# Final aggregation: the last row tile computed, summed and measured in two column blocks

A Trainium2 kernel in raw Bass, reviewed for correctness before it was run.

## The reference

~~~python
import numpy as np
import jax
import jax.numpy as jnp
def _softmax(x, axis=-1):
    return jax.nn.softmax(x, axis=axis)
def _gelu(x):
    return jax.nn.gelu(x, approximate=True)
def _silu(x):
    return jax.nn.silu(x)
def _sigmoid(x):
    return jax.nn.sigmoid(x)
def _layernorm(x, axis=-1, eps=1e-05):
    m = jnp.mean(x, axis=axis, keepdims=True)
    v = jnp.var(x, axis=axis, keepdims=True)
    return (x - m) / jnp.sqrt(v + eps)
def _scatter_add(tgt, idx, src, axis=0):
    return tgt.at[idx].add(src)
def _segment_sum(src, seg, n):
    return jax.ops.segment_sum(src, seg, n)
kernel_name = 'mk_adj_resnorm_d4_adj_r2_aa1e63'
def setup_inputs(seed: int=0):
    np.random.seed(seed)
    _w = jnp.asarray
    def _rec_inputs():
        import jax
        import jax.numpy as jnp
        _gk = jax.random.key(seed)
        x = -0.0002928 + 1 * jax.random.normal(jax.random.fold_in(_gk, 1), (2048, 256), jnp.float32)
        _w = (1.0 + jnp.arange(2048, dtype=jnp.float32)) ** (-0.5)
        _w = _w / _w.mean()
        _pij = jnp.clip(0.000976562 * _w[:, None] * _w[None, :], 0.0, 1.0)
        _a = jax.random.uniform(jax.random.fold_in(_gk, 2), (2048, 2048)) < _pij
        _af = _a.astype(jnp.float32)
        adj = _af
        return (x, adj)
    x, adj = _rec_inputs()
    def _L0_gnn_setup():
        import jax, jax.numpy as jnp
        import numpy as np
        N = 4096
        D_IN = 256
        HEADS = 8
        DPH = 256 // HEADS
        EDGE_P = 0.01
        key = jax.random.key(seed)
        k1, k2, k3 = jax.random.split(key, 3)
        H = jax.random.normal(k1, (N, D_IN), dtype=jnp.float32)
        adj = (jax.random.uniform(k2, (N, N)) < EDGE_P).astype(jnp.float32)
        limit = float(np.sqrt(6.0 / (D_IN + DPH)))
        W = jax.random.uniform(k3, (HEADS, D_IN, DPH), jnp.float32, -limit, limit)
        b = jnp.zeros((HEADS, DPH), jnp.float32)
        return {'H': H, 'adj': adj, 'W': W, 'b': b}
    _L0_gnn_all = _L0_gnn_setup()
    _L0_gnn_in = {k: v for k, v in _L0_gnn_all.items() if k in ('W', 'b')}
    del _L0_gnn_all
    def _L1_gnn_setup():
        import jax, jax.numpy as jnp
        import numpy as np
        N_HEADS = 4
        N_HIDDEN = 256
        SLOPE = 0.01
        NEG = -1000000000.0
        key = jax.random.key(seed)
        k1, k2, k3, k4 = jax.random.split(key, 4)
        N, F_IN = (4096, 256)
        h = jax.random.normal(k1, (N, F_IN), dtype=jnp.float32)
        W = jax.random.normal(k2, (F_IN, N_HIDDEN * N_HEADS), dtype=jnp.float32) * 0.05
        a = jax.random.normal(k3, (N_HEADS, 2 * N_HIDDEN, 1), dtype=jnp.float32) * 0.05
        adj_mat = jnp.where(jax.random.uniform(k4, (N, N)) < 0.01, 0.0, NEG).astype(jnp.float32)
        return {'h': h, 'adj_mat': adj_mat, 'W': W, 'a': a}
    _L1_gnn_all = _L1_gnn_setup()
    _L1_gnn_in = {k: v for k, v in _L1_gnn_all.items() if k in ('W', 'a')}
    del _L1_gnn_all
    def _L2_gnn_setup():
        import jax, jax.numpy as jnp
        import numpy as np
        N = 4096
        D = 256
        H = 256
        def _graph_conv(feats, adj, W, b):
            agg = adj @ feats
            cat = jnp.concatenate([feats, agg], axis=-1)
            return jax.nn.relu(jnp.einsum('nd,df->nf', cat, W) + b)
        key = jax.random.key(seed)
        k1, k2, k3, k4 = jax.random.split(key, 4)
        x = jax.random.normal(k1, (N, D), dtype=jnp.float32)
        adj = jax.random.uniform(k2, (N, N), dtype=jnp.float32)
        adj = adj / jnp.sum(adj, axis=-1, keepdims=True)
        lim1 = float(np.sqrt(6.0 / (2 * D + H)))
        lim2 = float(np.sqrt(6.0 / (2 * H + H)))
        W1 = jax.random.uniform(k3, (2 * D, H), dtype=jnp.float32, minval=-lim1, maxval=lim1)
        W2 = jax.random.uniform(k4, (2 * H, H), dtype=jnp.float32, minval=-lim2, maxval=lim2)
        b1 = jnp.zeros((H,), dtype=jnp.float32)
        b2 = jnp.zeros((H,), dtype=jnp.float32)
        return {'x': x, 'adj': adj, 'W1': W1, 'b1': b1, 'W2': W2, 'b2': b2}
    _L2_gnn_all = _L2_gnn_setup()
    _L2_gnn_in = {k: v for k, v in _L2_gnn_all.items() if k in ('W1', 'b1', 'W2', 'b2')}
    del _L2_gnn_all
    def _L3_gnn_setup():
        import jax, jax.numpy as jnp
        import numpy as np
        N = 4096
        IN_F = 256
        OUT_F = 256
        key = jax.random.key(seed)
        k1, k2, k3 = jax.random.split(key, 3)
        x = jax.random.normal(k1, (N, IN_F), dtype=jnp.float32)
        adj = jax.random.uniform(k2, (N, N), dtype=jnp.float32)
        W = jax.random.normal(k3, (IN_F, OUT_F), dtype=jnp.float32) * 0.1
        return {'x': x, 'adj': adj, 'W': W}
    _L3_gnn_all = _L3_gnn_setup()
    _L3_gnn_in = {k: v for k, v in _L3_gnn_all.items() if k in ('W',)}
    del _L3_gnn_all
    return {'x': x, 'adj': adj, 'L0_gnn_W': _L0_gnn_in['W'], 'L0_gnn_b': _L0_gnn_in['b'], 'L1_gnn_W': _L1_gnn_in['W'], 'L1_gnn_a': _L1_gnn_in['a'], 'L2_gnn_W1': _L2_gnn_in['W1'], 'L2_gnn_b1': _L2_gnn_in['b1'], 'L2_gnn_W2': _L2_gnn_in['W2'], 'L2_gnn_b2': _L2_gnn_in['b2'], 'L3_gnn_W': _L3_gnn_in['W']}
def reference(x, adj, L0_gnn_W, L0_gnn_b, L1_gnn_W, L1_gnn_a, L2_gnn_W1, L2_gnn_b1, L2_gnn_W2, L2_gnn_b2, L3_gnn_W):
    import jax
    import jax.numpy as jnp
    def _L0_gnn_ref(H, adj, W, b):
        import jax, jax.numpy as jnp
        import numpy as np
        N = 4096
        D_IN = 256
        HEADS = 8
        DPH = 256 // HEADS
        EDGE_P = 0.01
        H_ = jnp.einsum('nd,hde->hne', H, W)
        out = jnp.einsum('nm,hme->hne', adj, H_) + b[:, None, :]
        return jnp.transpose(out, (1, 0, 2)).reshape(H.shape[0], HEADS * DPH)
    def _L1_gnn_ref(h, adj_mat, W, a):
        import jax, jax.numpy as jnp
        import numpy as np
        N_HEADS = 4
        N_HIDDEN = 256
        SLOPE = 0.01
        NEG = -1000000000.0
        N = h.shape[0]
        ht = (h @ W).reshape(N, N_HEADS, N_HIDDEN).transpose(1, 0, 2)
        a_src = a[:, :N_HIDDEN, 0]
        a_dst = a[:, N_HIDDEN:, 0]
        src = jnp.einsum('hnd,hd->hn', ht, a_src)
        dst = jnp.einsum('hnd,hd->hn', ht, a_dst)
        e = jax.nn.leaky_relu(src[:, :, None] + dst[:, None, :], SLOPE) + adj_mat[None]
        att = jax.nn.softmax(e, axis=-1)
        h_prime = jnp.einsum('hij,hjd->hid', att, ht)
        return h_prime.mean(axis=0)
    def _L2_gnn_ref(x, adj, W1, b1, W2, b2):
        import jax, jax.numpy as jnp
        import numpy as np
        N = 4096
        D = 256
        H = 256
        def _graph_conv(feats, adj, W, b):
            agg = adj @ feats
            cat = jnp.concatenate([feats, agg], axis=-1)
            return jax.nn.relu(jnp.einsum('nd,df->nf', cat, W) + b)
        h = _graph_conv(x, adj, W1, b1)
        out = jax.nn.relu(_graph_conv(h, adj, W2, b2) + h)
        return out
    def _L3_gnn_ref(x, adj, W):
        import jax, jax.numpy as jnp
        import numpy as np
        N = 4096
        IN_F = 256
        OUT_F = 256
        n = adj.shape[0]
        adj_hat = adj + jnp.eye(n, dtype=adj.dtype)
        degree = adj_hat.sum(axis=1)
        d_inv_sqrt = degree ** (-0.5)
        adj_norm = d_inv_sqrt[:, None] * adj_hat * d_inv_sqrt[None, :]
        return jax.nn.relu(adj_norm @ x @ W)
    x = _layernorm(x + _L0_gnn_ref(x, adj, L0_gnn_W, L0_gnn_b), axis=-1)
    x = _layernorm(x + _L1_gnn_ref(x, adj, L1_gnn_W, L1_gnn_a), axis=-1)
    x = _layernorm(x + _L2_gnn_ref(x, adj, L2_gnn_W1, L2_gnn_b1, L2_gnn_W2, L2_gnn_b2), axis=-1)
    x = _layernorm(x + _L3_gnn_ref(x, adj, L3_gnn_W), axis=-1)
    return x
_drawn_inputs = setup_inputs
def setup_inputs(seed=0):
    import zlib
    import numpy as np
    out = dict(_drawn_inputs(seed))
    spreads = {'L0_gnn_b': (0.0, 0.1), 'L2_gnn_b1': (0.0, 0.1), 'L2_gnn_b2': (0.0, 0.1)}
    factors = {}
    for name, (base, spread) in spreads.items():
        noise = np.random.default_rng([zlib.crc32(name.encode()), seed]).standard_normal(out[name].shape)
        drawn = base * np.exp(spread * noise) if base else spread * noise
        out[name] = jnp.asarray(drawn.astype(out[name].dtype))
    for name, factor in factors.items():
        out[name] = (out[name] * factor).astype(out[name].dtype)
    return out
~~~

## The kernel before

This version passed the check below.

Parts that the change does not touch are left out, as marked.

~~~python
import math
from contextlib import ExitStack
import concourse.bass as bass
from concourse import mybir
def graph_stack(nc, x_in, adj_in, w0_in, b0_in, w1_in, a_in, w2a_in, b1_in, w2b_in, b2_in, w3_in, out):
    F32, F16, BF16 = mybir.dt.float32, mybir.dt.float16, mybir.dt.bfloat16
    ALU, ACT, AX = mybir.AluOpType, mybir.ActivationFunctionType, mybir.AxisListType
    P = 128
    N, D = x_in.shape
    T = N // P
    H, A2 = a_in.shape[0], a_in.shape[1]
    K2 = D // P
    KI = 2 * K2 * P
    R = 4
    CH = 2 * R * P
    BANKS = CH // P
    SLOTS = 4
    GROUPS = (N // CH) * H
    STEPS = GROUPS * T
    PW = D + 2
    WS = 64.0
    LCAP = 6 * math.log(2.0)
    SLOPE = 0.01
    EPS = 1e-5
    AHEAD = 3
    POOL_LOWS = 6
    NL = 16
    LW = N // (NL // 2)
    JH = T // 2
    FIRST_LOADS = (0, 2, 1, 3)
    FIRST_CASTS = 5
    ctx = ExitStack()
    with ctx:
        def sb(name, shape, dt):
            return ctx.enter_context(nc.sbuf_tensor(name, shape, dt))
        def sem(name):
            return ctx.enter_context(nc.semaphore(name))
        adj = sb("adj", [P, T, N], BF16)
        x = sb("x", [P, T, D], F32)
        arena = sb("arena", [P, 2 * T * H * PW // 2], F32)
        w0 = sb("w0", [P, 2, K2, D], F16)
        w1 = sb("w1", [P, 2, K2, H * D], F16)
        w2a = sb("w2a", [P, 2, K2, 2 * D], F16)
        w2b = sb("w2b", [P, 2, K2, 2 * D], F16)
        w3 = sb("w3", [P, 2, K2, D], F16)
        rho = sb("rho", [P, 2, CH], F32)
        ring_a = sb("ring_a", [P, SLOTS, CH], F32)
        ring_hl = sb("ring_hl", [P, SLOTS, 2, CH], F16)
        ident = sb("ident", [P, P], F16)
        ident_f = sb("ident_f", [P, P], F32)
        head_of = sb("head_of", [P, H], F32)
        stat = sb("stat", [P, R, 6], F32)
        mv = sb("mv", [P, R, 2], F32)
        veps = sb("veps", [P, R], F32)
        rstd = sb("rstd", [P, R], F32)
        epsv = sb("epsv", [P, 1], F32)
        capv = sb("capv", [P, 1], F32)
        y = sb("y", [P, BANKS, D], F32)
        dsel = sb("dsel", [P, H], F32)
        dcol = sb("dcol", [P, 1], F32)
        held = sb("held", [P, 1], F32)
        total = sb("total", [P, R, D], F32)
        b12 = w0[:, :, :, :].rearrange("p a k f -> p (a k f)").bitcast(F32).rearrange("p (a f) -> p a f", a=2)
        bias0 = total[:, R - 1, :]
        neghalf = sb("neghalf", [P, T], F32)
        deg = sb("deg", [P, T], F32)
        degp = sb("degp", [P, T], F32)
        dis = sb("dis", [P, T], F32)
        disw = sb("disw", [P, T], F32)
        dis2w = sb("dis2w", [P, T], F32)
        wa = sb("wa", [P, K2, 2, H], F32)
        was = sb("was", [P, 2, K2, 2, H], F16)
        sd = sb("sd", [P, 2, H, T], F32)
        dall = sd[:, 1, :, :].rearrange("p h t -> p t h")
        dmx = sb("dmx", [P, H], F32)
        dmb = sb("dmb", [P, H], F32)
        bias_g = sb("bias_g", [P, H], F32)
        bias_b = sb("bias_b", [P, H], F32)
        gam = sb("gam", [P, H, T], F32)
        shift = sb("shift", [P, H, T], F32)
        rden = sb("rden", [P, BANKS], F32)
        ps = ctx.enter_context(nc.psum_tensor("ps", [P, 8, 512], F32))
        s_dram = nc.dram_tensor("s_scratch", [H, N], F32, kind="Internal").ap()
        def part(base, words, dt, text, **kw):
            v = base[:, words[0]:words[1]]
            if dt is not F32:
                v = v.bitcast(dt)
            return v.rearrange(text, **kw) if text else v
        PSET = T * 2 * PW // 2
        pset = [part(arena, (s * PSET, (s + 1) * PSET), F16, "p (t q f) -> p t q f", t=T, q=2) for s in range(2)]
        own = part(arena, (2 * PSET, 2 * PSET + T * D), F32, "p (t f) -> p t f", t=T)
        hid = part(arena, (2 * PSET + T * D, 2 * PSET + 2 * T * D), F32, "p (t f) -> p t f", t=T)
        STAGES = 4
        SW = JH * LW
        stage = part(arena, (PSET, PSET + STAGES * SW), F32, "p (s w) -> p s w", s=STAGES)
        w1f = part(arena, (PSET + STAGES * SW, PSET + STAGES * SW + K2 * H * D), F32, "p (k h f) -> p k h f", k=K2, h=H)
        o = PSET + STAGES * SW + K2 * H * D
        w1ff = w1f.rearrange("p k h f -> p k (h f)")
        abc = part(arena, (o, o + H * A2), F32, "p (h s f) -> p h s f", h=H, s=2)
        VW = T * H * PW // 2
        val = [part(arena, (s * VW, (s + 1) * VW), F16, "p (t h f) -> p t h f", t=T, h=H) for s in range(2)]
        a_flat = ring_a[:, :, :].rearrange("p a c -> p (a c)")
        xs = part(a_flat, (0, R * D), F16, "p (s q f) -> p s q f", s=R, q=2)
        w0f = part(a_flat, (R * D, R * D + K2 * D), F32, "p (k f) -> p k f", k=K2)
        w3f = part(a_flat, (R * D + K2 * D, R * D + 2 * K2 * D), F32, "p (k f) -> p k f", k=K2)
        r_flat = rho[:, :, :].rearrange("p a c -> p (a c)")
        w2af = part(r_flat, (0, 4 * D), F32, "p (s k f) -> p k s f", s=2, k=K2)
        w2bf = part(r_flat, (4 * D, 8 * D), F32, "p (s k f) -> p k s f", s=2, k=K2)
        SROWS = H * T
        srow = r_flat[0:SROWS, 0:P]
        prod = part(a_flat, (2 * CH, 2 * CH + H * D), F32, "p (h f) -> p h f", h=H)
        xt = ring_hl[:, :, :, :].rearrange("p a b c -> p (a b c)").rearrange("p (t c) -> p t c", t=T)
        tbank = [ps[:, 4 + b, 0:KI // 2].bitcast(F16) for b in range(2)]
        ld_x = [sem(f"ld_x{i}") for i in range(R + 1)]
        ld_adj = [sem(f"ld_adj{i}") for i in range(STAGES)]
        ld_w0, ld_w3, ld_w1, ld_w2a, ld_w2b, ld_a, ld_b, ld_b12 = (sem(n) for n in (
            "ld_w0", "ld_w3", "ld_w1", "ld_w2a", "ld_w2b", "ld_a", "ld_b", "ld_b12"))
        s_cast, s_cast_act = sem("s_cast"), sem("s_cast_act")
        s_id0, s_id, s_one, s_nh = sem("s_id0"), sem("s_id"), sem("s_one"), sem("s_nh")
        s_wh, s_wl = sem("s_wh"), sem("s_wl")
        s_prod, s_wa, s_wah, s_was = sem("s_prod"), sem("s_wa"), sem("s_wah"), sem("s_was")
        s_xb = sem("s_xb")
        s_hi, s_lo = sem("s_hi"), sem("s_lo")
        s_t, s_xt = sem("s_t"), sem("s_xt")
        s_td = sem("s_td")
        s_tc = [sem(f"s_tc{i}") for i in range(2)]
        s_w, s_ph, s_c = sem("s_w"), sem("s_ph"), sem("s_c")
        s_acc, s_sum = sem("s_acc"), sem("s_sum")
        s_deg, s_degp, s_dis, s_disw = sem("s_deg"), sem("s_degp"), sem("s_dis"), sem("s_disw")
        s_u, s_v, s_h = sem("s_u"), sem("s_v"), sem("s_h")
        s_stat, s_aggr, s_ve, s_rstd, s_norm = (sem(n) for n in ("s_stat", "s_aggr", "s_ve", "s_rstd", "s_norm"))
        s_dmx, s_dmb, s_bias, s_shift, s_gam, s_ones = (sem(n) for n in (
            "s_dmx", "s_dmb", "s_bias", "s_shift", "s_gam", "s_ones"))
        s_ht, s_yh, s_yl = sem("s_ht"), sem("s_yh"), sem("s_yl")
        s_srow = sem("s_srow")
        s_idf, s_hs, s_turn, s_sr = sem("s_idf"), sem("s_hs"), sem("s_turn"), sem("s_sr")
        ld_rho = [sem(f"ld_rho{i}") for i in range(2)]
        s_dsel, s_dcol, s_cap, s_rx = sem("s_dsel"), sem("s_dcol"), sem("s_cap"), sem("s_rx")
        s_e, s_a, s_ah = sem("s_e"), sem("s_a"), sem("s_ah")
        s_al = sem("s_al")
        s_mm = sem("s_mm")
        s_z = sem("s_z")
        s_rd, s_ev, s_add = sem("s_rd"), sem("s_ev"), sem("s_add")
        s_out = sem("s_out")
        def tiles(eng, lo, hi, body):
            t = lo
            while t % R and t < hi:
                body(t, t % R)
                t += 1
            if hi - t > R:
                with eng.Fori(t // R, hi // R) as r:
                    for u in range(R):
                        body(r * R + u, u)
            else:
                for u in range(t, hi):
                    body(u, u % R)
        def groups(eng, body, after):
            body(0, 0, 0)
            with eng.Fori(0, H - 1) as c:
                body(c * 2 + 1, c, 1)
# ... lines 161 to 163 left out
        def x_loaded(t):
            return ld_x[t // R + 1 if t else 0], 16
        def cast_done(n):
            if n < FIRST_CASTS:
                return s_cast, 2 * ((FIRST_LOADS.index(n) if n < STAGES else n) + 1)
            return (s_cast, n + FIRST_CASTS + 1) if n % 2 == 0 else (s_cast_act, n - FIRST_CASTS + 2)
        def cast_of(n):
            src = stage[:, n % STAGES, :].rearrange("p (j w) -> p j w", j=JH)
            return adj[:, (n % 2) * JH:(n % 2 + 1) * JH, (n // 2) * LW:(n // 2 + 1) * LW], src
        EARLY = T - R - 1
        def by_pe(k, t):
# ... lines 175 to 184 left out
        def _(sp):
            xr = x_in.rearrange("(t p) d -> p t d", p=P)
            sp.dma_start(x[:, 0, :], xr[:, 0, :]).then_inc(ld_x[0], 16)
            for r in range(R):
                first = max(r * R, 1)
                sp.dma_start(x[:, first:(r + 1) * R, :], xr[:, first:(r + 1) * R, :]).then_inc(ld_x[r + 1], 16)
            sp.dma_start(bias0, b0_in.rearrange("(a n) -> a n", a=1).partition_broadcast(P)).then_inc(ld_b, 16)
            adj_n = adj_in.rearrange("c h p w -> (c h) p w")
# ... lines 193 to 246 left out
        LAST_BANKS = [*range(R, BANKS), *range(R)]
# ... lines 248 to 251 left out
        def _(act):
# ... lines 253 to 275 left out
            def joint(k, src, ready, between={}):
# ... lines 277 to 280 left out
                for t in range(1 + AHEAD - 1, T + AHEAD + 1):
# ... lines 282 to 287 left out
                    if t - AHEAD in between:
                        between[t - AHEAD]()
            def lagged(k, first=0):
                def one(t, u):
                    take_t(k, t, u)
                    if k != 1:
                        take_p(k, t, u)
                tiles(act, first, T, one)
            def w1_hi(kk):
                act.wait_ge(ld_w1, 16)
                ins = nc.scalar.activation(w1[:, 0, kk, :], w1ff[:, kk, :], ACT.Copy, scale=WS)
                if kk == K2 - 1:
                    ins.then_inc(s_wh, 1)
            joint(0, x, lambda e, t: e.wait_ge(*x_loaded(t)), {11: lambda: w1_hi(0), 12: lambda: w1_hi(1)})
            act.wait_ge(s_w, T)
# ... lines 303 to 323 left out
            act.wait_ge(s_wl, 3)
            nc.scalar.activation(srow, ps[0:SROWS, 7, 0:P], ACT.Copy).then_inc(s_sr, 1)
            def rho_exp(h, q):
                act.wait_ge(ld_rho[q], (h + 1) * 16)
                nc.scalar.activation(rho[:, q, :], rho[:, q, :], ACT.Exp, scale=-(1 - SLOPE),
                                     bias=capv[:, :]).then_inc(s_rx, 1)
            def value_hi(t, u):
                for half in range(2):
                    act.wait_ge(s_ht, t * 2 + (half + 1))
                    nc.scalar.activation(
                        val[0][:, at(t, 1), 2 * half:2 * half + 2, 0:D].rearrange("p a h f -> p (a h) f"),
# ... lines 335 to 366 left out
            def scale_attention(p):
                for b in range(BANKS):
                    act.wait_ge(s_rd, p * BANKS + (b + 1))
                    nc.scalar.activation(y[:, b, :], ps[:, b, 0:D], ACT.Copy, scale=rden[:, b:b + 1]).then_inc(s_ev, 1)
            def group(p, h, q):
                first = isinstance(p, int) and p == 0
# ... lines 373 to 398 left out
        def _(pe):
            def transpose(k, t, u):
# ... lines 401 to 403 left out
                for c in range(2 * K2):
                    ins = nc.tensor.transpose(tbank[u % 2][:, c * P:(c + 1) * P],
                                              xs[:, u, c // K2, (c % K2) * P:(c % K2 + 1) * P], ident[:, :])
                ins.then_inc(s_t, 1)
            TERMS = [(0, 0), (0, 1), (1, 0)]
            def project(k, t, u):
# ... lines 410 to 428 left out
                if k == 1:
                    for n, (a, b, kk) in enumerate(steps):
                        ins = nc.tensor.matmul(bank[:, 0:2 * H], xpart(a, kk),
                                               was[:, b, kk, :, :].rearrange("p s h -> p (s h)"),
                                               start=(n == 0), stop=(n == len(steps) - 1))
                    ins.then_inc(s_w, 1)
                    return
                w = prep_w[k]
                width = w.shape[3]
                for n, (a, b, kk) in enumerate(steps):
                    ins = nc.tensor.matmul(bank[:, 0:width], xpart(a, kk), w[:, b, kk, :],
                                           start=(n == 0), stop=(n == len(steps) - 1))
                ins.then_inc(s_w, 1)
            def agg_step(a, k, it, bank, j, done):
                width = D + 1 if a == 0 else D
                pp = pset[k % 2]
                lhs = adj[:, j, at(it * P, P)]
                nc.tensor.matmul(ps[:, bank, 0:width], lhs, pp[:, j, 0, 0:width], start=(j == 0), stop=False)
                ins = nc.tensor.matmul(ps[:, bank, 0:D], lhs, pp[:, j, 1, 0:D], start=False, stop=(j == T - 1))
                if done:
                    ins.then_inc(s_acc, 1)
            def group0(a, k, js):
                if 0 in js and len(js) > 1:
                    order = [(j, it) for it in range(R) for j in js]
                else:
                    order = [(j, it) for j in js for it in range(R)]
                for n, (j, it) in enumerate(order):
                    if n < len(js) or it == 0:
                        pe.wait_ge(s_c, k * T + j + 1)
                    if j == 0 and a > 0:
                        pe.wait_ge(s_sum, (a - 1) * T + T - R + it + 1)
                    agg_step(a, k, it, it, j, j == T - 1)
            def joint(k, a, due, ready=lambda j: None):
                if k == 0:
                    transpose(k, 0, 0)
                j = 0
                for t in range(T):
                    if t + 1 < T and k == 0:
                        transpose(k, t + 1, (t + 1) % R)
                    project(k, t, t % R)
                    while j < due(t):
                        ready(j)
                        group0(a, k, [j])
                        j += 1
                while j < T:
                    group0(a, k, [j])
                    j += 1
            def rest(a, knext, ready):
                k = (0, 2, 3, 4)[a]
                def one(t, u):
                    pe.wait_ge(s_sum, t + (a * T - R + 1))
                    prep = knext is not None and not (isinstance(t, int) and t == R)
                    for j in range(T):
                        if j % JH == 0:
                            ready(t, u, j // JH)
                        if j == T // 4 and prep and knext < 3:
                            transpose(knext, t - R - 1, (u - 1) % R)
                        if j == (T - 2 if knext in (3, 4) else T // 2 + 2) and prep:
                            project(knext, t - R - 1, (u - 1) % R)
                        agg_step(a, k, t, u, j, j == T - 1)
                one(R, 0)
                tiles(pe, R + 1, T, one)
            def tail(k, a):
                e = T - R
                plan = [([], e - 1, None), ([0, 1, 2], e, e - 1), ([3, 4], e + 1, e), ([5, 6], e + 2, e + 1),
                        ([7, 8], e + 3, e + 2), ([9, 10], None, e + 3), (list(range(11, T)), None, None)]
                for js, tt, tp in plan:
                    group0(a, k, js)
                    if tt is not None:
                        transpose(k, tt, tt % R)
                    if tp is not None:
                        project(k, tp, tp % R)
            pe.wait_ge(s_id, 1)
            def columns_cast(j):
                if j == 0:
                    pe.wait_ge(s_one, 1)
                if j % JH == 0:
                    pe.wait_ge(*cast_done(STAGES // 2 + j // JH))
            joint(0, 0, lambda t: 2 * (t + 1 - T) + T - 1, columns_cast)
            def cast_ready(t, u, half):
                if half == 0:
                    pe.wait_ge(s_cast, t + (FIRST_CASTS + 1 - u % 2))
                else:
                    pe.wait_ge(s_cast_act, t + (3 - FIRST_CASTS - u % 2))
                if isinstance(t, int) and t == R + 1:
                    pe.wait_ge(s_was, 1)
            rest(0, 1, cast_ready)
            def values_half(t, u, half):
                xtt = tile_of(xt, t)
                if not (isinstance(t, int) and t < R):
                    pe.wait_ge(s_yl, t * 2 + (half + 1 - 2 * R))
                steps = [(a, b, kk) for kk in range(K2) for a, b in TERMS]
                for n, (a, b, kk) in enumerate(steps):
                    ins = nc.tensor.matmul(ps[:, 2 * u + half, :], xtt[:, (a * K2 + kk) * P:(a * K2 + kk + 1) * P],
                                           w1[:, b, kk, half * 512:(half + 1) * 512],
                                           start=(n == 0), stop=(n == len(steps) - 1))
                ins.then_inc(s_ht, 1)
            def values(t, u):
                for half in range(2):
                    values_half(t, u, half)
            pe.wait_ge(s_wl, 5)
            transpose(1, T - R - 1, R - 1)
            transpose(1, T - R, 0)
            for n in range(R):
                pe.wait_ge(s_sum, T - R + n + 1)
                values_half(n // 2, n // 2, n % 2)
                project(1, T - R - 1 + n, (n - 1) % R)
# ... lines 536 to 550 left out
            def group(p, h, q):
                first = isinstance(p, int) and p == 0
                for jt in range(T):
                    pe.wait_ge(s_al, p * T + (jt + 1))
                    for b in range(BANKS):
# ... lines 556 to 569 left out
                        if jt == T - 1:
                            ins.then_inc(s_z, 1)
                    if jt < T - 1:
                        ins.then_inc(s_mm, 1)
            group(0, 0, 0)
            with pe.Fori(0, H - 1) as c:
# ... lines 576 to 588 left out
        def _(dve):
# ... lines 590 to 595 left out
            def take(k, t, u):
                b = prep_bank(k, u)
                if k == 1:
                    dve.wait_ge(s_w, t + (k * T + 1))
                    nc.vector.tensor_scalar(sd[:, :, :, at(t, 1)].rearrange("p s h a -> p (s h a)"), b[:, 0:2 * H],
                                            1 / WS, None, ALU.mult).then_inc(s_c, 1)
                    return
                dve.wait_ge(s_ph, t + ((k - (k > 1)) * T + 1))
# ... lines 604 to 610 left out
                nc.vector.scalar_tensor_tensor(lo, src, disw[:, at(t, 1)] if k == 4 else 1 / WS, hi,
                                               op0=ALU.mult, op1=ALU.subtract).then_inc(s_c, 1)
            def hold(s, value):
                dve.wait_ge(s, value)
                nc.vector.memset(held[:, :], 0.0)
            def statistics(l, slot):
                nc.vector.bn_stats(stat[:, slot, :], x[:, l - T, :]).then_inc(s_stat, 1)
                hold(s_stat, l + 1)
                nc.vector.bn_aggr(mv[:, slot, :], stat[:, slot, :]).then_inc(s_aggr, 1)
            def normalise(l, slot, xt_, src):
                dve.wait_ge(s_rstd, l + 1)
                nc.vector.tensor_scalar(xt_, src, mv[:, slot, 0:1], rstd[:, slot:slot + 1],
                                        ALU.subtract, ALU.mult).then_inc(s_norm, 1)
            def stages(a, k, t, u):
                q, l = t + a * T, t + (a - 2) * T
                acc, xt_, ot, ht_, tot = ps[:, u, 0:D], tile_of(x, t), tile_of(own, t), tile_of(hid, t), total[:, u, :]
                def first():
                    if a == 0 and isinstance(t, int) and t == 0:
                        dve.wait_ge(s_xb, T)
                    dve.wait_ge(s_acc, q + 1)
                    if a == 0:
                        nc.vector.tensor_copy(deg[:, at(t, 1)], ps[:, u, D:D + 1]).then_inc(s_deg, 1)
                        nc.vector.tensor_tensor(tot, acc, xt_, ALU.add).then_inc(s_sum, 1)
                    elif a == 3:
                        nc.vector.scalar_tensor_tensor(ot, acc, dis[:, at(t, 1)], ot, op0=ALU.mult, op1=ALU.add)\
                          .then_inc(s_sum, 1)
                    else:
                        nc.vector.tensor_tensor(ht_ if a == 1 else ot, acc, ot, ALU.add).then_inc(s_sum, 1)
                def relu():
                    dve.wait_ge(s_sum, q + 1)
                    if a == 1:
                        nc.vector.tensor_scalar(ht_, ht_, 0.0, None, ALU.max).then_inc(s_h, 1)
                    elif a == 2:
                        nc.vector.scalar_tensor_tensor(ot, ot, 0.0, ht_, op0=ALU.max, op1=ALU.add).then_inc(s_u, 1)
                def residual():
                    if a == 2:
                        dve.wait_ge(s_u, t + 1)
                    else:
                        dve.wait_ge(s_sum, q + 1)
                    nc.vector.scalar_tensor_tensor(tot, ot, 0.0, xt_, op0=ALU.max, op1=ALU.add).then_inc(s_v, 1)
                def stats():
                    if a == 0:
                        dve.wait_ge(s_sum, q + 1)
                    else:
                        dve.wait_ge(s_v, l + 1)
                    nc.vector.bn_stats(stat[:, u, :], tot).then_inc(s_stat, 1)
                def aggregate_stats():
                    hold(s_stat, q + 1)
                    nc.vector.bn_aggr(mv[:, u, :], stat[:, u, :]).then_inc(s_aggr, 1)
                out_ = [first]
                if a in (1, 2):
                    out_.append(relu)
                if a > 1:
                    out_.append(residual)
                if a != 1:
                    out_ += [stats, aggregate_stats]
                late_ = [lambda: normalise(q, u, xt_, tot)] if a != 1 else []
                def split():
                    if k < 3:
                        dve.wait_ge(s_t, t + (k * T - R + 1))
                    elif k == 3 and isinstance(t, int) and t < R:
                        dve.wait_ge(*conv_turned(t + T - R))
                    elif isinstance(t, int) and (t < R or t >= EARLY + R):
                        dve.wait_ge(s_t, by_pe(*((k, t - R) if t >= R else (k - 1, t + T - R))) + 1)
                    else:
                        dve.wait_ge(s_td, by_dma(k, t - R))
                    if a == 1:
                        dve.wait_ge(s_h, t + 1)
                        nc.vector.tensor_scalar(xs[:, u, 0, :], ht_, 0.0, None, ALU.max).then_inc(s_hi, 1)
                    else:
                        nc.vector.tensor_scalar(xs[:, u, 0, :], tot, mv[:, u, 0:1], rstd[:, u:u + 1],
                                                ALU.subtract, ALU.mult).then_inc(s_hi, 1)
                if k is not None:
                    late_.append(split)
                return out_, late_
            def first_sums(a, k):
                lines = [sum(stages(a, k, t, t), []) for t in range(R)]
                for s, st in enumerate(lines[0]):
                    st()
                    if 0 < s < R:
                        lines[s][0]()
                for line in lines[len(lines[0]):]:
                    line[0]()
                rows = len(lines[0])
                for s in range(1, rows + 1):
                    for t in (1, 2):
                        if 1 <= s - (t - 1) < rows:
                            lines[t][s - (t - 1)]()
                for n, st in enumerate(lines[3][1:]):
                    if n + 1 == len(lines[3]) - len(stages(a, k, 3, 3)[1]) and k is not None:
                        take(k, 0, 0)
                    st()
            def other_sums(a, k, fill={}):
                def one(t, u):
                    early, late_ = stages(a, k, t, u)[0], stages(a, k, t - 1, (u - 1) % R)[1]
                    if isinstance(t, int) and t == R:
                        late_ = []
                    if k is not None and not (isinstance(t, int) and t == R and a > 0):
                        late_.append(lambda: take(k, t - R, u))
                    if isinstance(t, int) and t in fill:
                        late_.append(fill[t])
                    for n in range(max(len(early), len(late_))):
                        for st in early[n:n + 1] + late_[n:n + 1]:
                            st()
                peeled = max(len(fill), 1)
                for t in range(R, R + peeled):
                    one(t, t % R)
                tiles(dve, R + peeled, T, one)
                for st in stages(a, k, T - 1, R - 1)[1]:
                    st()
                if k is not None:
                    for t in range(T - R, T):
                        take(k, t, t % R)
            def sum_products(n):
                dve.wait_ge(s_prod, n + 1)
                heads = slice(2 * (n % 2), 2 * (n % 2) + 2)
                nc.vector.reduce_sum(wa[:, n // 4, n // 2 % 2, heads], prod[:, heads], axis=AX.X).then_inc(s_wa, 1)
            CAST, SUM = cast_n, sum_products
            between = {5: [(CAST, 0)], 7: [(CAST, 2)], 9: [(CAST, 1)], 11: [(CAST, 3)], 12: [(SUM, 0)],
                       13: [(SUM, 1), (SUM, 2)], 14: [(SUM, 3), (CAST, 4), (SUM, 4)], 15: [(SUM, 5)],
                       16: [(SUM, 6)]}
            for t in range(T + AHEAD + 1):
                if t < T:
                    dve.wait_ge(*x_loaded(t))
                    split_lo(0, t, t % R, x)
                if t == 0:
                    dve.wait_ge(s_wh, 1)
                    nc.vector.scalar_tensor_tensor(w0[:, 1, :, :], w0f, WS, w0[:, 0, :, :],
                                                   op0=ALU.mult, op1=ALU.subtract).then_inc(s_wl, 1)
                if t > AHEAD:
                    take(0, t - AHEAD - 1, (t - AHEAD - 1) % R)
                for step, n in between.get(t - AHEAD, []):
                    step(n)
            def weight_lo(n, buf, src, halves=range(K2)):
                dve.wait_ge(s_wh, n + 1)
                for kk in halves:
                    hi, lo = buf[:, 0, kk, :], buf[:, 1, kk, :]
                    if n in (2, 3):
                        hi, lo = (v.rearrange("p (s f) -> p s f", s=2) for v in (hi, lo))
                    ins = nc.vector.scalar_tensor_tensor(lo, src[:, kk], WS, hi, op0=ALU.mult, op1=ALU.subtract)
                if kk == K2 - 1:
                    ins.then_inc(s_wl, 1)
            def was_lo():
                dve.wait_ge(s_wah, 1)
                nc.vector.scalar_tensor_tensor(was[:, 1], wa[:, :, :, :], WS, was[:, 0],
                                               op0=ALU.mult, op1=ALU.subtract).then_inc(s_was, 1)
            fill = {0: was_lo, 1: lambda: weight_lo(3, w2b, w2bf), 2: lambda: cast_n(8),
                    3: lambda: weight_lo(4, w3, w3f), 4: lambda: cast_n(10), 5: lambda: weight_lo(1, w1, w1ff),
                    6: lambda: cast_n(12), 7: lambda: cast_n(14)}
            lines = [stages(0, 1, t, t) for t in range(R)]
            for line in lines:
                line[0][0]()
            sum_products(7)
            for t, (early, late_) in enumerate(lines):
                for st in early[1:]:
                    st()
                fill[t]()
# ... lines 768 to 775 left out
            dve.wait_ge(s_dmb, 1)
            nc.vector.tensor_scalar(bias_b[:, :], dmb[:, :], -SLOPE, None, ALU.mult).then_inc(s_bias, 1)
            nc.vector.tensor_scalar(bias_g[:, :], dmb[:, :], -(1 - SLOPE), LCAP, ALU.mult, ALU.add).then_inc(s_bias, 1)
            dve.wait_ge(s_bias, 2)
            for h in range(H):
# ... lines 781 to 788 left out
            dve.wait_ge(s_sr, 1)
            nc.vector.tensor_scalar(srow, srow, dcol[0:SROWS, :], 0.0, ALU.add, ALU.max).then_inc(s_cap, 1)
            def value_lo(t, u):
                for half in range(2):
                    dve.wait_ge(s_yh, t * 2 + (half + 1))
                    hi, lo = (val[s][:, at(t, 1), 2 * half:2 * half + 2, 0:D].rearrange("p a h f -> p (a h) f")
                              for s in range(2))
                    nc.vector.scalar_tensor_tensor(lo, ps[:, 2 * u + half, :].rearrange("p (h f) -> p h f", h=2),
                                                   1 / WS, hi, op0=ALU.mult, op1=ALU.subtract).then_inc(s_yl, 1)
            value_lo(0, 0)
            nc.vector.memset(val[0][:, :, :, D], float(H)).then_inc(s_ones, 1)
# ... lines 800 to 821 left out
            def invert_sums(p, banks):
                for b in banks:
                    dve.wait_ge(s_z, p * BANKS + (b + 1))
                    nc.vector.reciprocal(rden[:, b:b + 1], ps[:, b, D:D + 1]).then_inc(s_rd, 1)
            def take_attention(p, q, banks=range(BANKS)):
                for n in range(BANKS + 1):
                    if n < BANKS:
                        b = banks[n]
                        dve.wait_ge(s_z, p * BANKS + (n + 1))
                        nc.vector.reciprocal(rden[:, b:b + 1], ps[:, b, D:D + 1]).then_inc(s_rd, 1)
                    if n == 0:
                        continue
# ... lines 834 to 836 left out
                    nc.vector.scalar_tensor_tensor(xt_, ps[:, b, 0:D], rden[:, b:b + 1], xt_,
                                                   op0=ALU.mult, op1=ALU.add).then_inc(s_ev, 1)
            def chunk_statistics(q, it):
                if it == 0:
# ... lines 841 to 885 left out
        def _(pool):
            nc.gpsimd.memset(ident[:, :], 0.0).then_inc(s_id0, 1)
            nc.gpsimd.memset(pset[0][:, :, 0, D:D + 1], 1.0).then_inc(s_one, 1)
            pool.wait_ge(s_id0, 1)
            nc.gpsimd.affine_select(out=ident[:, :], in_=ident[:, :], compare_op=ALU.not_equal, fill=1.0, base=0,
# ... lines 891 to 905 left out
            def add_b0(t, u):
                pool.wait_ge(s_lo, t + 1)
                nc.gpsimd.tensor_tensor(tile_of(x, t), tile_of(x, t), bias0, ALU.add).then_inc(s_xb, 1)
            tiles(pool, 0, T, add_b0)
            pool.wait_ge(ld_w1, 16)
# ... lines 911 to 917 left out
            def inv_std(l, slot):
                pool.wait_ge(s_aggr, l + 1)
                nc.gpsimd.tensor_tensor(veps[:, slot:slot + 1], mv[:, slot, 1:2], epsv[:, :], ALU.add).then_inc(s_ve, 1)
                pool.wait_ge(s_ve, l + 1)
                nc.gpsimd.tensor_tensor(rstd[:, slot:slot + 1], veps[:, slot:slot + 1], neghalf[:, 0:1], ALU.pow)\
# ... lines 923 to 930 left out
            pool.wait_ge(s_dmx, 1)
            nc.gpsimd.partition_all_reduce(dmb[:, :], dmx[:, :], P, bass.bass_isa.ReduceOp.max).then_inc(s_dmb, 1)
            pool.wait_ge(s_deg, T)
            nc.gpsimd.tensor_scalar(degp[:, :], deg[:, :], 1.0, None, ALU.add).then_inc(s_degp, 1)
            pool.wait_ge(s_degp, 1)
            nc.gpsimd.tensor_tensor(dis[:, :], degp[:, :], neghalf[:, :], ALU.pow).then_inc(s_dis, 1)
            pool.wait_ge(s_dis, 1)
            nc.gpsimd.tensor_scalar(disw[:, :], dis[:, :], 1 / WS, None, ALU.mult).then_inc(s_disw, 1)
            pool.wait_ge(s_disw, 1)
            nc.gpsimd.tensor_tensor(dis2w[:, :], disw[:, :], dis[:, :], ALU.mult).then_inc(s_disw, 1)
            for p in range(GROUPS - 1):
                for half in range(2):
                    pool.wait_ge(s_ev, p * BANKS + (half + 1) * R)
                    first = (p % 2) * BANKS + half * R
                    nc.gpsimd.dma_start(x[:, first:first + R, :], y[:, half * R:(half + 1) * R, :], accum_op=ALU.add)\
# ... lines 946 to 956 left out
_ORDER = ["x", "adj", "L0_gnn_W", "L0_gnn_b", "L1_gnn_W", "L1_gnn_a", "L2_gnn_W1", "L2_gnn_b1", "L2_gnn_W2",
          "L2_gnn_b2", "L3_gnn_W"]
def kernel(**inputs):
# ... lines 960 to 973 left out
    for k in _ORDER:
        a = np.ascontiguousarray(host[k])
        arrays[f"in_{k}"] = a
        args.append(nc.dram_tensor(f"in_{k}", a.shape, _mybir.dt.from_np(a.dtype), kind="ExternalInput").ap())
    args.append(nc.dram_tensor("out_x", host["x"].shape, _mybir.dt.float32, kind="ExternalOutput").ap())
# ... lines 979 to 982 left out
~~~

## The change

The change shortens the tail of the last layer, where nothing is left to hide the vector work on row tile 15. The tensor engine accumulates that tile in two column blocks, 0:192 and then 192:256, and signals each one separately. The vector engine can then scale, add the residual and take statistics for the front block while the remaining 64 columns are still being multiplied. The two sets of statistics are merged by one `bn_aggr`, after which the normalisation goes on as before.

~~~diff
--- before.py
+++ after.py
@@ -22,8 +22,9 @@
     LCAP = 6 * math.log(2.0)
     SLOPE = 0.01
     EPS = 1e-5
     AHEAD = 3
+    FRONT = 192
     POOL_LOWS = 6
     NL = 16
     LW = N // (NL // 2)
     JH = T // 2
@@ -49,8 +50,9 @@
         ident = sb("ident", [P, P], F16)
         ident_f = sb("ident_f", [P, P], F32)
         head_of = sb("head_of", [P, H], F32)
         stat = sb("stat", [P, R, 6], F32)
+        stat_end = sb("stat_end", [P, 2, 6], F32)
         mv = sb("mv", [P, R, 2], F32)
         veps = sb("veps", [P, R], F32)
         rstd = sb("rstd", [P, R], F32)
         epsv = sb("epsv", [P, 1], F32)
@@ -123,8 +125,9 @@
         s_hi, s_lo = sem("s_hi"), sem("s_lo")
         s_t, s_xt = sem("s_t"), sem("s_xt")
         s_td = sem("s_td")
         s_tc = [sem(f"s_tc{i}") for i in range(2)]
+        s_accp, s_sump, s_vp = sem("s_accp"), sem("s_sump"), sem("s_vp")
         s_w, s_ph, s_c = sem("s_w"), sem("s_ph"), sem("s_c")
         s_acc, s_sum = sem("s_acc"), sem("s_sum")
         s_deg, s_degp, s_dis, s_disw = sem("s_deg"), sem("s_degp"), sem("s_dis"), sem("s_disw")
         s_u, s_v, s_h = sem("s_u"), sem("s_v"), sem("s_h")
@@ -472,8 +475,18 @@
                         j += 1
                 while j < T:
                     group0(a, k, [j])
                     j += 1
+            def last_tile():
+                pe.wait_ge(s_sum, 4 * T - R)
+                for lo, hi, done in ((0, FRONT, s_accp), (FRONT, D, s_acc)):
+                    for j in range(T):
+                        lhs = adj[:, j, (T - 1) * P:T * P]
+                        for half, first in ((0, j == 0), (1, False)):
+                            ins = nc.tensor.matmul(ps[:, R - 1, lo:hi], lhs,
+                                                   pset[0][:, j, half, lo:hi],
+                                                   start=first, stop=(half == 1 and j == T - 1))
+                    ins.then_inc(done, 1)
             def rest(a, knext, ready):
                 k = (0, 2, 3, 4)[a]
                 def one(t, u):
                     pe.wait_ge(s_sum, t + (a * T - R + 1))
@@ -486,9 +499,13 @@
                         if j == (T - 2 if knext in (3, 4) else T // 2 + 2) and prep:
                             project(knext, t - R - 1, (u - 1) % R)
                         agg_step(a, k, t, u, j, j == T - 1)
                 one(R, 0)
-                tiles(pe, R + 1, T, one)
+                tiles(pe, R + 1, T if a < 3 else T - R, one)
+                if a == 3:
+                    for t in range(T - R, T - 1):
+                        one(t, t % R)
+                    last_tile()
             def tail(k, a):
                 e = T - R
                 plan = [([], e - 1, None), ([0, 1, 2], e, e - 1), ([3, 4], e + 1, e), ([5, 6], e + 2, e + 1),
                         ([7, 8], e + 3, e + 2), ([9, 10], None, e + 3), (list(range(11, T)), None, None)]
@@ -699,8 +716,26 @@
                 for n, st in enumerate(lines[3][1:]):
                     if n + 1 == len(lines[3]) - len(stages(a, k, 3, 3)[1]) and k is not None:
                         take(k, 0, 0)
                     st()
+            def last_sums():
+                t, u = T - 1, R - 1
+                for st in stages(3, None, t - 1, u - 1)[1]:
+                    st()
+                for n, (lo, hi) in enumerate(((0, FRONT), (FRONT, D))):
+                    s_done, s_s, s_r = ((s_accp, s_sump, s_vp), (s_acc, s_sum, s_v))[n]
+                    dve.wait_ge(s_done, (1, 4 * T)[n])
+                    ot, tot = own[:, t, lo:hi], total[:, u, lo:hi]
+                    nc.vector.scalar_tensor_tensor(ot, ps[:, u, lo:hi], dis[:, t:t + 1], ot,
+                                                   op0=ALU.mult, op1=ALU.add).then_inc(s_s, 1)
+                    dve.wait_ge(s_s, (1, 4 * T)[n])
+                    nc.vector.scalar_tensor_tensor(tot, ot, 0.0, x[:, t, lo:hi], op0=ALU.max, op1=ALU.add)\
+                      .then_inc(s_r, 1)
+                    dve.wait_ge(s_r, (1, 2 * T)[n])
+                    ins = nc.vector.bn_stats(stat_end[:, n, :], tot)
+                ins.then_inc(s_stat, 1)
+                hold(s_stat, 4 * T)
+                nc.vector.bn_aggr(mv[:, u, :], stat_end[:, :, :]).then_inc(s_aggr, 1)
             def other_sums(a, k, fill={}):
                 def one(t, u):
                     early, late_ = stages(a, k, t, u)[0], stages(a, k, t - 1, (u - 1) % R)[1]
                     if isinstance(t, int) and t == R:
@@ -714,9 +749,13 @@
                             st()
                 peeled = max(len(fill), 1)
                 for t in range(R, R + peeled):
                     one(t, t % R)
-                tiles(dve, R + peeled, T, one)
+                tiles(dve, R + peeled, T if k is not None else T - R, one)
+                if k is None:
+                    for t in range(T - R, T - 1):
+                        one(t, t % R)
+                    last_sums()
                 for st in stages(a, k, T - 1, R - 1)[1]:
                     st()
                 if k is not None:
                     for t in range(T - R, T):
~~~

## The check

The check is the build for the chip, then a run in the instruction-level simulator with its race detector on. The run must end, and the outputs must be finite and agree with the reference within bounds. The ways it can end:

A. it passes
B. a data race: two accesses to the same memory (SBUF, PSUM or DRAM) that nothing orders, a PSUM bank conflict among them
C. a semaphore race: a wait that different increments can meet, or an increment or clear that is not ordered with a wait and can change what the wait sees
D. deadlock or hang: instructions wait on each other for ever, whether the build finds the cycle, the simulator stops, or the run times out
E. NaN or inf turns up in an output or on the way
F. wrong values: finite, but they differ from the reference by more than the check allows
G. a read of memory that was never written or still holds another tile's data, or an access out of bounds
H. the build refuses the kernel: no space, an operand or instruction that the hardware rules do not allow, or a check of the builder such as low-precision accumulation
I. the chip stops the program with an error

## The review, before the run

Constants: T = 16, R = 4, D = 256, FRONT = 192. The affected tile is t = 15, slot u = 3, PSUM bank 3.

**PSUM bank 3 (least trusted).** `last_tile` writes `ps[:, R - 1, lo:hi]` for both blocks, so both land in bank 3. `ps` is `[P, 8, 512]` fp32, which makes each second index one 2 KiB bank.
- After the front block's 32 matmuls, `ins.then_inc(done, 1)` raises `s_accp`. PE goes straight on to columns 192:256 with no wait in between.
- DVE passes `dve.wait_ge(s_done, (1, 4 * T)[n])` at `s_accp` = 1 and reads `ps[:, u, 0:192]` from the same bank and all four quadrants.
- PE has 32 more matmuls of 64 columns to run, at least 32 × 25 ns = 800 ns. The DVE read takes about (120 + 192) / 0.96 ≈ 325 ns. The two overlap by design.
- No semaphore holds PE back until `s_sump`, and nothing makes DVE wait for `s_acc` before the front read.

The Trainium skill's page "PSUM — Partial Sum Buffer" says that a TensorE write and a VectorE read on one bank and quadrant collide even at disjoint columns, and that the guard must go by bank, not by address. The unchanged code keeps to this: `rest` waits on `s_sum` before reusing a bank, and attention banks are signalled one by one with `s_z`. This is the first place where PE writes a bank that DVE is reading.

**Written bits.** The second block's `start=True` clears the bits of the whole bank, but not the data. The front group has finished by then, so its sums survive. The bits alone do no harm.

**Bank reuse.** `pe.wait_ge(s_sum, 4 * T - R)` is 60. The old wait for t = 15 was 15 + 48 − 4 + 1 = 60, so tile 11 has left bank 3. Safe.

**Semaphore counts.**
- `s_acc` gets one increment from the second block and reaches 64, which DVE awaits.
- `s_sum` reaches 64 and `s_v` reaches 32 = 2T, each incremented only for n = 1.
- `s_accp`, `s_sump` and `s_vp` each get one increment and are awaited at 1.
- `s_stat` gets one increment after the loop and reaches 64, matching `hold(s_stat, 4 * T)`. `s_aggr` reaches 64 for the last `inv_std`.

**Trips.** `tiles(pe, 5, 12, one)` runs 5, 6, 7 and then 8..11 unrolled, because 12 − 8 is not greater than R. Tiles 12..14 follow, then `last_tile`. DVE takes the same tiles. `last_sums` runs tile 14's late stage, and the existing loop normalises tile 15. Nothing is skipped or run twice.

**SBUF order.** `tot` is written, awaited through `s_vp` or `s_v`, then read by `bn_stats`. `own` and `dis` are ordered as before. The first `bn_stats` precedes the signalled one on the same in-order engine, as in `weight_lo`. `mv[:, 3]` is rewritten only after DVE waited on `s_rstd` for tile 11.

**Operands.** k = 4 uses `pset[0]`. The slices of `adj`, `pset`, `x` and `total` agree in shape. `stat_end` is `[P, 2, 6]` and fully written.

**Numerics.** The products and their order per column are unchanged. The 192/64 split relies on `bn_aggr` weighting by count. No shown line proves that, so a small risk remains.

**Space.** `stat_end` costs 48 bytes per partition. The kernel's own SBUF tensors already take roughly 224,300 of 229,376 bytes, before any DMA scratch is counted, so SBUF is nearly full and there is a small build risk.

**Deadlock.** PE needs only `s_sum` = 60, and DVE needs only PE and Pool progress. No cycle appears.

Chances: A 15%, B 74%, C 1%, D 1%, E 1%, F 3%, G 1%, H 3%, I 1%.
Forecast: B

## The result

The version failed with a data race.

~~~text
PsumBankConflict: PSUM bank conflict (core 0): DVE READ(ps) and the earlier PE WRITE(ps) both use PSUM bank 3, partitions 0-31, and nothing orders them: the earlier instruction is PE instruction #5987 and engine DVE is only synchronized with PE instructions through #5961. Two engines may not access one 2048-byte PSUM bank within the same 32-partition quadrant at the same time, reads included and whether or not their bytes overlap (here partitions 0-127 on PE and 0-127 on DVE): the bank is one single-ported RAM per partition and the hardware does not arbitrate. On trn2 the NEFF runs to completion and NRT reports TRAINIUM_NC_ERROR_TYPE_PSUM_COLLISION (NRT_EXEC_COMPLETED_WITH_ERR, code 1004), a colliding read can return corrupted data and a colliding Activation or DVE write is mostly dropped; measured for every pairing of a PE write, an Activation read or write and a DVE read or write in one block, clean across quadrants and across banks. Order the two with a semaphore wait, or put them on different banks. (neuron-cc's scheduler fences such pairs, in a pass concourse does not run; Tile serializes the accesses to each PSUM bank.)
Prior Instruction I-7746 :  PE Matmult out=[dt.float32@ps_set+1728:[[4096, 128], [1, 64]]] in=[dt.float16@arena_set+6642:[[33024, 128], [1, 64]], dt.bfloat16@adj_set+26496:[[32768, 128], [1, 128]]] start_tensor_calc=False stop_tensor_calc=False tile_size=(128, 128) tile_position=(0, 0) 
Current Instruction I-9949 : DVE TensorScalarPtr wait:S[s_accp]>=1 out=[dt.float32@arena_set+12096:[[16512, 128], [1, 192]]] in=[dt.float32@ps_set+1536:[[4096, 128], [1, 192]], dt.float32@dis_set+15:[[16, 128], [1, 1]], dt.float32@arena_set+12096:[[16512, 128], [1, 192]]] op0=AluOpType.mult reverse0=False op1=AluOpType.add reverse1=False apply_transpose=False is_tensor_scalar_addr=False is_scalar_tensor_tensor=True is_tensor_tensor_scan=False negate_second_output=False  update:S[s_sump]++1
~~~

## The repair

A later version passed the same check. Against the failing version:

~~~diff
--- before.py
+++ after.py
@@ -472,23 +472,23 @@
                     while j < due(t):
                         ready(j)
                         group0(a, k, [j])
                         j += 1
                 while j < T:
                     group0(a, k, [j])
                     j += 1
             def last_tile():
                 pe.wait_ge(s_sum, 4 * T - R)
-                for lo, hi, done in ((0, FRONT, s_accp), (FRONT, D, s_acc)):
+                for b, lo, hi, done in ((R - 1, 0, FRONT, s_accp), (R, FRONT, D, s_acc)):
                     for j in range(T):
                         lhs = adj[:, j, (T - 1) * P:T * P]
                         for half, first in ((0, j == 0), (1, False)):
-                            ins = nc.tensor.matmul(ps[:, R - 1, lo:hi], lhs,
+                            ins = nc.tensor.matmul(ps[:, b, lo:hi], lhs,
                                                    pset[0][:, j, half, lo:hi],
                                                    start=first, stop=(half == 1 and j == T - 1))
                     ins.then_inc(done, 1)
             def rest(a, knext, ready):
                 k = (0, 2, 3, 4)[a]
                 def one(t, u):
                     pe.wait_ge(s_sum, t + (a * T - R + 1))
                     prep = knext is not None and not (isinstance(t, int) and t == R)
                     for j in range(T):
@@ -719,19 +719,19 @@
                     st()
             def last_sums():
                 t, u = T - 1, R - 1
                 for st in stages(3, None, t - 1, u - 1)[1]:
                     st()
                 for n, (lo, hi) in enumerate(((0, FRONT), (FRONT, D))):
                     s_done, s_s, s_r = ((s_accp, s_sump, s_vp), (s_acc, s_sum, s_v))[n]
                     dve.wait_ge(s_done, (1, 4 * T)[n])
                     ot, tot = own[:, t, lo:hi], total[:, u, lo:hi]
-                    nc.vector.scalar_tensor_tensor(ot, ps[:, u, lo:hi], dis[:, t:t + 1], ot,
+                    nc.vector.scalar_tensor_tensor(ot, ps[:, u + n, lo:hi], dis[:, t:t + 1], ot,
                                                    op0=ALU.mult, op1=ALU.add).then_inc(s_s, 1)
                     dve.wait_ge(s_s, (1, 4 * T)[n])
                     nc.vector.scalar_tensor_tensor(tot, ot, 0.0, x[:, t, lo:hi], op0=ALU.max, op1=ALU.add)\
                       .then_inc(s_r, 1)
                     dve.wait_ge(s_r, (1, 2 * T)[n])
                     ins = nc.vector.bn_stats(stat_end[:, n, :], tot)
                 ins.then_inc(s_stat, 1)
                 hold(s_stat, 4 * T)
                 nc.vector.bn_aggr(mv[:, u, :], stat_end[:, :, :]).then_inc(s_aggr, 1)
~~~

## Which parts matter

Each of these was run through the same check:

- only the part of the repair at lines 481 to 481 (from `for lo, hi, done in ((0, FRONT, s_accp), (FRONT, D, s_acc)):`) of the failing version: failed with a data race, as before
- only the part of the repair at lines 728 to 728 (from `nc.vector.scalar_tensor_tensor(ot, ps[:, u, lo:hi], dis[:, t:t + 1], o`) of the failing version: failed with a data race, as before
- the repair without its part at lines 485 to 485 (from `ins = nc.tensor.matmul(ps[:, R - 1, lo:hi], lhs,`) of the failing version: failed with a data race, as before
- the repair without its part at lines 728 to 728 (from `nc.vector.scalar_tensor_tensor(ot, ps[:, u, lo:hi], dis[:, t:t + 1], o`) of the failing version: gave wrong values ("output 0 (2048, 256): relative error 5.919e-02 (under 2e-2 is asked for); farthest at (1927, 228): 4.9059343338012695 for 1.4061251878738403")

## Why

**The fault.** `last_tile` sends both column blocks to one PSUM bank: `nc.tensor.matmul(ps[:, R - 1, lo:hi], lhs,`. `ps` is `[P, 8, 512]` fp32, so index 3 is a whole 2 KiB bank, and columns 0:192 and 192:256 share it. The front block ends with `ins.then_inc(done, 1)` on `s_accp`, and PE goes straight to the back block. On the other side, `dve.wait_ge(s_done, (1, 4 * T)[n])` lets DVE read `ps[:, u, lo:hi]` with u = 3 once `s_accp` is 1. Nothing orders that read against the back block.

**The message, counted out.**
- The DVE read starts at `ps_set+1536` = 3 · 512 with 192 columns. It waits on `S[s_accp]>=1`, and its scalar is `dis_set+15`, so it is the front sum of tile 15.
- The PE write starts at `ps_set+1728` = 1536 + 192 with 64 columns, so it belongs to the back block.
- Its moving operand is at `arena_set+6642` in fp16. With 258 elements per (j, half) row, 6642 − 192 = 6450 = 25 · 258, which gives j = 12, half = 1. The weights agree: `adj_set+26496` = 12 · 2048 + 15 · 128.
- That is the 26th matmul of the back block, and #5987 − 26 = #5961. So #5961, the last PE instruction DVE is synchronized with, fits the last front matmul, which raised `s_accp`.

The bytes do not overlap. The conflict is by bank and 32-partition quadrant.

**The repair.** Three lines change.
- Line 481 adds a bank `b` to the tuple: `R - 1` for the front block and `R` for the back. Alone it changes no instruction, and the run with only this part raced as before.
- Line 485 uses `b` as the matmul destination. This removes the race, because PE now writes bank 4 while DVE reads bank 3. Without it, lines 481 and 728 together still raced.
- Line 728 makes DVE read `ps[:, u + n, lo:hi]`, so the back block is fetched from bank 4. Alone it still raced, because the front read stays in bank 3 beside PE's back writes.

Line 728 is needed for the values. Without it the race was gone, but the output was wrong, farthest at (1927, 228). Row 1927 is 15 · 128 + 7 and column 228 lies in 192:256: the back block of tile 15. DVE then read bank 3 at columns no block of tile 15 had written. The last full-width group there was tile 11 (11 % 4 = 3), so the values were stale but finite. The front block's `start` clears written bits, not data.

The repair cures the fault. The two engines really use separate banks, the overlap is kept, and the values agree. The new semaphores, `stat_end`, the two-part `bn_aggr` and the peeled loops stay as they were in the version that passed, so none of them had to change.

**Alternative.** `pe.wait_ge(s_sump, 1)` before the back block would order the two on one bank, at the cost of the overlap with the front PSUM read; the front residual add and statistics could still run beside the back block (not run).

**Not settled.** `prep_bank` is left out, so the earlier ordering of bank 4 cannot be fully read from the code. It rests on the repaired version passing with the race detector on. No timing is shown, so the gain from the split is unknown.

## On a chip

Yes, it would be expected to do harm. The Trainium skill's page "PSUM — Partial Sum Buffer" reports that a TensorE write overlapping a VectorE read on one bank and quadrant raises `PSUM_COLLISION` on trn2, even at disjoint columns: the run ends with status 1004 and colliding reads mostly return wrong data. This kernel itself was not run on a chip.

## The review in hindsight

The forecast was right, in both letter and place. The deciding step was to translate `ps[:, R - 1, lo:hi]` into a bank number for both passes of the loop and then ask what PE does after `s_accp`: "PE goes straight on to columns 192:256 with no wait in between." From there the disjoint columns gave no protection, because the guard has to go by bank.

The review also separated the written-bits question from the collision. The second `start=True` clears the bits of the whole bank but leaves the front sums in place, so wrong accumulation was not the first failure. The two-part `bn_aggr`, which it left as a small numerical risk, is unchanged in the version that passed. So are the semaphore counts and trip counts that it closed.

## What to carry to other kernels

When one accumulation is cut into column blocks so that a reader can start early, check which bank each block lands in. On PSUM, disjoint columns of one bank do not make a PE write and a DVE read independent; where they share a 32-partition quadrant, they need another bank or a semaphore between them. When a block moves to another bank, move the reader's index too: moving only the writer cleared the race here, but left the reader on finite stale sums and gave wrong values.
